# Token phase: the h1 staging buffer is dropped, and projections land in xn, are stored to DRAM from there and are normalised in place

A Trainium2 kernel in raw Bass, reviewed for correctness before it was run.

## The reference

~~~python
import numpy as np
import jax
import jax.numpy as jnp
def _softmax(x, axis=-1):
    return jax.nn.softmax(x, axis=axis)
def _gelu(x):
    return jax.nn.gelu(x, approximate=True)
def _silu(x):
    return jax.nn.silu(x)
def _sigmoid(x):
    return jax.nn.sigmoid(x)
def _layernorm(x, axis=-1, eps=1e-05):
    m = jnp.mean(x, axis=axis, keepdims=True)
    v = jnp.var(x, axis=axis, keepdims=True)
    return (x - m) / jnp.sqrt(v + eps)
def _scatter_add(tgt, idx, src, axis=0):
    return tgt.at[idx].add(src)
def _segment_sum(src, seg, n):
    return jax.ops.segment_sum(src, seg, n)
kernel_name = 'mk_audio_tower_d1_tok_audfeat1024_r4_acee5c'
def setup_inputs(seed: int=0):
    np.random.seed(seed)
    _w = jnp.asarray
    def _rec_inputs():
        import jax
        import jax.numpy as jnp
        _rk = jax.random.key(seed)
        x = -0.000125008 + 0.999885 * jax.random.normal(jax.random.fold_in(_rk, 1), (128, 125, 256), jnp.float32)
        return x
    x = _rec_inputs()
    def _L0_tok_setup():
        import jax, jax.numpy as jnp
        import numpy as np
        H = 32
        DECAY = 0.9
        key = jax.random.key(seed)
        ks = jax.random.split(key, 6)
        B, T, D = (8, 1024, 256)
        x = jax.random.normal(ks[0], (B, T, D), dtype=jnp.float32)
        s = 1.0 / np.sqrt(D)
        Wv = jax.random.normal(ks[1], (D, D), dtype=jnp.float32) * s
        bv = jax.random.normal(ks[2], (D,), dtype=jnp.float32) * s
        Wo = jax.random.normal(ks[3], (D, D), dtype=jnp.float32) * s
        bo = jax.random.normal(ks[4], (D,), dtype=jnp.float32) * s
        w = jnp.asarray(DECAY ** np.arange(H), dtype=jnp.float32)
        decay_w = w / jnp.sum(w)
        return {'x': x, 'Wv': Wv, 'bv': bv, 'Wo': Wo, 'bo': bo, 'decay_w': decay_w}
    _L0_tok_all = _L0_tok_setup()
    _L0_tok_in = {k: v for k, v in _L0_tok_all.items() if k in ('Wv', 'bv', 'Wo', 'bo', 'decay_w')}
    del _L0_tok_all
    def _L0_attn_setup():
        import jax, jax.numpy as jnp
        import numpy as np
        import math
        H = 256
        NHALF = 32
        B = 4
        L = 1024
        DT_MIN, DT_MAX = (0.001, 0.1)
        def _kernel(log_dt, log_A_real, A_imag, C, L_len):
            dt = jnp.exp(log_dt)
            A = -jnp.exp(log_A_real) + 1j * A_imag
            Cc = C[..., 0] + 1j * C[..., 1]
            dtA = A * dt[:, None]
            Cw = Cc * (jnp.exp(dtA) - 1.0) / A
            l = jnp.arange(L_len)
            vand = jnp.exp(dtA[..., None] * l)
            K = 2.0 * jnp.einsum('hn,hnl->hl', Cw, vand).real
            return K
        key = jax.random.key(seed)
        k_x, k_dt, k_c, k_d = jax.random.split(key, 4)
        x = jax.random.normal(k_x, (B, L, H), dtype=jnp.float32)
        log_dt = jax.random.uniform(k_dt, (H,), dtype=jnp.float32) * (math.log(DT_MAX) - math.log(DT_MIN)) + math.log(DT_MIN)
        log_A_real = jnp.log(0.5 * jnp.ones((H, NHALF), dtype=jnp.float32))
        A_imag = math.pi * jnp.broadcast_to(jnp.arange(NHALF, dtype=jnp.float32), (H, NHALF))
        C = jax.random.normal(k_c, (H, NHALF, 2), dtype=jnp.float32) / math.sqrt(NHALF)
        D = jax.random.normal(k_d, (H,), dtype=jnp.float32)
        return {'x': x, 'log_dt': log_dt, 'log_A_real': log_A_real, 'A_imag': A_imag, 'C': C, 'D': D}
    _L0_attn_all = _L0_attn_setup()
    _L0_attn_in = {k: v for k, v in _L0_attn_all.items() if k in ('log_dt', 'log_A_real', 'A_imag', 'C', 'D')}
    del _L0_attn_all
    def _L0_ffn_setup():
        import jax, jax.numpy as jnp
        import numpy as np
        N_EMBD = 256
        N_EXPERTS = 8
        TOP_K = 2
        CAPACITY_FACTOR = 1.25
        key = jax.random.key(seed)
        ks = jax.random.split(key, 8)
        B, T, C, E, H = (8, 512, N_EMBD, N_EXPERTS, 4 * N_EMBD)
        w = lambda k, shape: jax.random.normal(k, shape, jnp.float32) * 0.02
        return {'x': jax.random.normal(ks[0], (B, T, C), jnp.float32), 'rW1': w(ks[1], (C, H)), 'rb1': jnp.zeros((H,), jnp.float32), 'rW2': w(ks[2], (H, H)), 'rb2': jnp.zeros((H,), jnp.float32), 'rW3': w(ks[3], (H, E)), 'rb3': jnp.zeros((E,), jnp.float32), 'eW1': w(ks[4], (E, C, H)), 'eb1': jnp.zeros((E, H), jnp.float32), 'eW2': w(ks[5], (E, H, C)), 'eb2': jnp.zeros((E, C), jnp.float32)}
    _L0_ffn_all = _L0_ffn_setup()
    _L0_ffn_in = {k: v for k, v in _L0_ffn_all.items() if k in ('rW1', 'rb1', 'rW2', 'rb2', 'rW3', 'rb3', 'eW1', 'eb1', 'eW2', 'eb2')}
    del _L0_ffn_all
    return {'x': x, 'L0_tok_Wv': _L0_tok_in['Wv'], 'L0_tok_bv': _L0_tok_in['bv'], 'L0_tok_Wo': _L0_tok_in['Wo'], 'L0_tok_bo': _L0_tok_in['bo'], 'L0_tok_decay_w': _L0_tok_in['decay_w'], 'L0_attn_log_dt': _L0_attn_in['log_dt'], 'L0_attn_log_A_real': _L0_attn_in['log_A_real'], 'L0_attn_A_imag': _L0_attn_in['A_imag'], 'L0_attn_C': _L0_attn_in['C'], 'L0_attn_D': _L0_attn_in['D'], 'L0_ffn_rW1': _L0_ffn_in['rW1'], 'L0_ffn_rb1': _L0_ffn_in['rb1'], 'L0_ffn_rW2': _L0_ffn_in['rW2'], 'L0_ffn_rb2': _L0_ffn_in['rb2'], 'L0_ffn_rW3': _L0_ffn_in['rW3'], 'L0_ffn_rb3': _L0_ffn_in['rb3'], 'L0_ffn_eW1': _L0_ffn_in['eW1'], 'L0_ffn_eb1': _L0_ffn_in['eb1'], 'L0_ffn_eW2': _L0_ffn_in['eW2'], 'L0_ffn_eb2': _L0_ffn_in['eb2']}
def reference(x, L0_tok_Wv, L0_tok_bv, L0_tok_Wo, L0_tok_bo, L0_tok_decay_w, L0_attn_log_dt, L0_attn_log_A_real, L0_attn_A_imag, L0_attn_C, L0_attn_D, L0_ffn_rW1, L0_ffn_rb1, L0_ffn_rW2, L0_ffn_rb2, L0_ffn_rW3, L0_ffn_rb3, L0_ffn_eW1, L0_ffn_eb1, L0_ffn_eW2, L0_ffn_eb2):
    import jax
    import jax.numpy as jnp
    def _L0_tok_ref(x, Wv, bv, Wo, bo, decay_w):
        import jax, jax.numpy as jnp
        import numpy as np
        H = 32
        DECAY = 0.9
        B, T, D = x.shape
        Hlen = decay_w.shape[0]
        x_pad = jnp.pad(x, ((0, 0), (Hlen, 0), (0, 0)))
        kernel = jnp.broadcast_to(decay_w[:, None, None], (Hlen, 1, D))
        s = jax.lax.conv_general_dilated(x_pad, kernel, window_strides=(1,), padding='VALID', dimension_numbers=('NWC', 'WIO', 'NWC'), feature_group_count=D)
        attended = s @ Wv.T + bv * jnp.sum(decay_w)
        return attended @ Wo.T + bo
    def _L0_attn_ref(x, log_dt, log_A_real, A_imag, C, D):
        import jax, jax.numpy as jnp
        import numpy as np
        import math
        H = 256
        NHALF = 32
        B = 4
        L = 1024
        DT_MIN, DT_MAX = (0.001, 0.1)
        def _kernel(log_dt, log_A_real, A_imag, C, L_len):
            dt = jnp.exp(log_dt)
            A = -jnp.exp(log_A_real) + 1j * A_imag
            Cc = C[..., 0] + 1j * C[..., 1]
            dtA = A * dt[:, None]
            Cw = Cc * (jnp.exp(dtA) - 1.0) / A
            l = jnp.arange(L_len)
            vand = jnp.exp(dtA[..., None] * l)
            K = 2.0 * jnp.einsum('hn,hnl->hl', Cw, vand).real
            return K
        xt = jnp.swapaxes(x, -1, -2)
        Lc = xt.shape[-1]
        K = _kernel(log_dt, log_A_real, A_imag, C, Lc)
        n = 2 * Lc
        Kf = jnp.fft.rfft(K.astype(jnp.float32), n=n)
        xf = jnp.fft.rfft(xt.astype(jnp.float32), n=n)
        y = jnp.fft.irfft(xf * Kf, n=n)[..., :Lc]
        y = y + xt * D[:, None]
        return jnp.swapaxes(y, -1, -2).astype(x.dtype)
    def _L0_ffn_ref(x, rW1, rb1, rW2, rb2, rW3, rb3, eW1, eb1, eW2, eb2):
        import jax, jax.numpy as jnp
        import numpy as np
        N_EMBD = 256
        N_EXPERTS = 8
        TOP_K = 2
        CAPACITY_FACTOR = 1.25
        B, T, C = x.shape
        E = rb3.shape[0]
        k = TOP_K
        capacity = int(T / E * CAPACITY_FACTOR)
        h = jax.nn.relu(x @ rW1 + rb1)
        h = jax.nn.relu(h @ rW2 + rb2)
        scales = jax.nn.softmax(h @ rW3 + rb3, axis=-1)
        topk_scales, topk_experts = jax.lax.top_k(scales, k)
        e_flat = topk_experts.reshape(B, T * k)
        onehot = jax.nn.one_hot(e_flat, E, dtype=jnp.int32)
        pos_excl = jnp.cumsum(onehot, axis=1) - onehot
        pos = jnp.take_along_axis(pos_excl, e_flat[..., None], axis=-1)[..., 0]
        keep = pos < capacity
        pos_c = jnp.where(keep, pos, capacity)
        b_idx = jnp.broadcast_to(jnp.arange(B)[:, None], (B, T * k))
        x_rep = jnp.repeat(x, k, axis=1)
        dispatched = jnp.zeros((E, B, capacity, C), x.dtype)
        dispatched = dispatched.at[e_flat, b_idx, pos_c].set(jnp.where(keep[..., None], x_rep, 0.0), mode='drop')
        hh = jax.nn.relu(jnp.einsum('ebnc,ech->ebnh', dispatched, eW1) + eb1[:, None, None, :])
        eout = jnp.einsum('ebnh,ehc->ebnc', hh, eW2) + eb2[:, None, None, :]
        gathered = eout[e_flat, b_idx, pos_c]
        gathered = jnp.where(keep[..., None], gathered, 0.0).reshape(B, T, k, C)
        out = jnp.sum(topk_scales[..., None] * gathered, axis=2)
        return out
    h = _L0_tok_ref(x, L0_tok_Wv, L0_tok_bv, L0_tok_Wo, L0_tok_bo, L0_tok_decay_w)
    h = h + _L0_attn_ref(_layernorm(h, axis=-1), L0_attn_log_dt, L0_attn_log_A_real, L0_attn_A_imag, L0_attn_C, L0_attn_D)
    h = h + _L0_ffn_ref(_layernorm(h, axis=-1), L0_ffn_rW1, L0_ffn_rb1, L0_ffn_rW2, L0_ffn_rb2, L0_ffn_rW3, L0_ffn_rb3, L0_ffn_eW1, L0_ffn_eb1, L0_ffn_eW2, L0_ffn_eb2)
    return h
_drawn_inputs = setup_inputs
def setup_inputs(seed=0):
    import zlib
    import numpy as np
    out = dict(_drawn_inputs(seed))
    spreads = {'L0_attn_log_A_real': (-0.6931471824645996, 0.6),
     'L0_ffn_rb1': (0.0, 0.601),
     'L0_ffn_rb2': (0.0, 0.441),
     'L0_ffn_rb3': (0.0, 0.49),
     'L0_ffn_eb1': (0.0, 0.8),
     'L0_ffn_eb2': (0.0, 0.703)}
    factors = {'L0_ffn_rW1': 3.397,
     'L0_ffn_rW2': 3.206,
     'L0_ffn_rW3': 3.06,
     'L0_ffn_eW1': 4.029,
     'L0_ffn_eW2': 3.139}
    for name, (base, spread) in spreads.items():
        noise = np.random.default_rng([zlib.crc32(name.encode()), seed]).standard_normal(out[name].shape)
        drawn = base * np.exp(spread * noise) if base else spread * noise
        out[name] = jnp.asarray(drawn.astype(out[name].dtype))
    for name, factor in factors.items():
        out[name] = (out[name] * factor).astype(out[name].dtype)
    return out
~~~

## The kernel before

This version passed the check below.

Parts that the change does not touch are left out, as marked.

~~~python
from contextlib import ExitStack
import concourse.bass as bass
from concourse import mybir
F32 = mybir.dt.float32
F32R = mybir.dt.float32r
BF16 = mybir.dt.bfloat16
I32 = mybir.dt.int32
ALU = mybir.AluOpType
ACT = mybir.ActivationFunctionType
AX = mybir.AxisListType.X
P = 128
B, TIN, C = 128, 125, 256
T = TIN + 1
TAPS = 32
NM = 32
CC = C // P
HID = 1024
HC = HID // P
E = 8
CAP = int(T / E * 1.25)
SL = E * CAP
HSL = SL // 2
EPS = 1e-5
GB = 4
NG = B // GB
GT = GB * T
PAIRS = B // 2
STEP = 4
TURNS = PAIRS // STEP
LPAD = 256
HANKEL = 32
HANKEL_SLOTS = 4
# ... lines 33 to 35 left out
ROUND = 12582912.0
TWO_PI = 6.283185307179586
# ... lines 38 to 40 left out
PI_BELOW = 3.1415925
def wait(eng, sem, value):
    if isinstance(value, int) and value <= 0:
        return
    eng.wait_ge(sem, value)
# ... lines 46 to 81 left out
RSTD_STEPS = 2 + 3 * 3
def load_hankel(eng, scratch, hankel, i, s):
    n = HANKEL // HANKEL_SLOTS
    rows = bass.AP(scratch["kern"].tensor, (i * HANKEL + s * n) * LPAD, [[1, T], [LPAD, n], [1, P]])
    eng.dma_start(hankel["rows"][:, s * n:(s + 1) * n, :], rows).then_inc(hankel["loaded"][s], 16)
def phase_tokens(nc, A, scratch, xn, hankel):
    h1_dram, kern_dram, taps_dram = scratch["h1"], scratch["kern"], scratch["taps"]
    with ExitStack() as ctx:
        def sb(name, shape, dt=F32):
            return ctx.enter_context(nc.sbuf_tensor(name, shape, dt))
        def sem(name):
            return ctx.enter_context(nc.semaphore(name))
        ident = sb("a_ident", [P, P])
        ones = sb("a_ones", [P, P])
        tap_row = sb("tap_row", [1, LPAD])
        tap_all = sb("tap_all", [P, TAPS])
        tap_sum = sb("tap_sum", [P, 1])
        conv_rev = sb("conv_rev", [TIN, T])
        conv = sb("conv", [TIN, T])
        wv = sb("wv", [P, CC, C])
        wo = sb("wo", [P, CC, C])
        woT = sb("woT", [P, CC, C])
        bv = sb("bv", [P, CC])
        bv_sum = sb("bv_sum", [P, CC])
        bv_rows = sb("bv_rows", [P, CC, T])
        bo_row = sb("bo_row", [1, C])
        PART = 32
        sel_f32 = sb("sel_f32", [2 * PART, T])
        sel = sb("sel", [2 * PART, T], F32R)
        bias = sb("bias", [2 * PART, 2, C], F32R)
        w_hi = sb("w_hi", [P, CC, C], F32R)
        w_lo = sb("w_lo", [P, CC, C], F32R)
        x_in = sb("x_in", [TIN, STEP, 2, C])
        s_hi = sb("s_hi", [P, STEP, 2 * CC * T], F32R)
        s_lo = sb("s_lo", [P, STEP, 2 * CC * T], F32R)
        h1 = sb("h1", [T, STEP, 2, C])
        stats = sb("stats", [T, 2 * STEP, 6])
        mv = sb("mv", [T, 2 * STEP, 2])
        var = sb("var", [T, 2 * STEP])
        rstd = sb("rstd", [T, 2 * STEP])
        newton = sb("newton", [T, 2 * STEP])
        shift = sb("shift", [T, 2 * STEP])
        far_space = ExitStack()
        def far(name, shape, dt=F32):
            return far_space.enter_context(nc.sbuf_tensor(name, shape, dt, side="right"))
        logs = far("logs", [P, 2 + CC * NM])
        exps = far("exps", [P, 2 + CC * NM])
        a_im = far("a_im", [P, CC, NM])
        c_in = far("c_in", [P, CC, NM, 2])
        d_skip = far("d_skip", [P, CC])
        s0 = far("s0", [P, 2 + CC * NM])
        s1 = far("s1", [P, 2 + CC * NM])
        s2 = far("s2", [P, 2 + CC * NM])
        s3 = far("s3", [P, 2 + CC * NM], I32)
        g = {n: far("g_" + n, [P, CC, NM]) for n in
             ("are", "xr", "yi", "mag", "sin", "cos", "zr", "zi", "den", "ir", "ii", "cr", "ci", "t", "u")}
        NA, NB = 8, 16
        vr = far("vr", [P, CC, NB, NM])
        vi = far("vi", [P, CC, NB, NM])
        ur = far("ur", [P, CC, NA, NM])
# ... lines 142 to 145 left out
        AH = NA // 4
# ... lines 147 to 150 left out
        hankel["rows"] = hankel["space"].enter_context(nc.sbuf_tensor("rows_in", [T, HANKEL, P], F32, side="right"))
        ps_s = [ctx.enter_context(nc.psum_tensor(f"ps_s{n}", [P, 512], F32)) for n in range(STEP)]
        ps_h = [ctx.enter_context(nc.psum_tensor(f"ps_h{n}", [P, 512], F32)) for n in range(STEP)]
        ps_w, ps_b = ps_h[0:CC], ps_h[CC]
        consts_made = sem("consts_made")
        taps_in = sem("taps_in")
# ... lines 157 to 171 left out
        x_loaded = [sem(f"x_loaded{k}") for k in range(STEP)]
        h1_stored = [sem(f"h1_stored{k}") for k in range(STEP)]
        conv_done = sem("conv_done")
        s_hi_ready = sem("s_hi_ready")
        s_lo_ready = sem("s_lo_ready")
        proj_done = sem("proj_done")
        h1_ready = sem("h1_ready")
        stats_done = sem("stats_done")
        aggr_done = sem("aggr_done")
        rstd_chain = sem("rstd_chain")
        norm_ready = sem("norm_ready")
        norm_done = sem("norm_done")
        sel_made = sem("sel_made")
        passed_act = sem("a_passed_act")
        passed_dve = sem("a_passed_dve")
        def load_x(sp, u, k):
            for t in (slice(0, 112), slice(112, TIN)):
                sp.dma_start(x_in[t, k], A["x"][bass.ds(2 * u, 2), t].rearrange("b t c -> t b c"))\
                  .then_inc(x_loaded[k], 16)
        block = ctx.enter_context(nc.Block())
        @block.sync
        def _(sp):
            sp.dma_start(wo[:], A["L0_tok_Wo"].rearrange("(k p) n -> p k n", p=P)).then_inc(weights_in, 16)
            sp.dma_start(wv[:], A["L0_tok_Wv"].rearrange("(k p) n -> p k n", p=P)).then_inc(weights_in, 16)
            sp.dma_start(bo_row[:], A["L0_tok_bo"].rearrange("(a n) -> a n", a=1)).then_inc(weights_in, 16)
            sp.dma_start(tap_all[:], bass.AP(A["L0_tok_decay_w"].tensor, 0, [[0, P], [1, TAPS]]))\
              .then_inc(weights_in, 16)
            for k in range(STEP):
                load_x(sp, k, k)
            def turn(i, load=True, store=True):
                if load:
                    for k in range(STEP):
                        wait(sp, conv_done, i * STEP + k + 1)
                        load_x(sp, (i + 1) * STEP + k, k)
                if store:
                    for k in range(STEP):
                        v = (i - 1) * STEP + k
                        wait(sp, h1_ready, v + 1)
                        sp.dma_start(h1_dram[:, bass.ds(2 * v, 2), :], h1[:, k]).then_inc(h1_stored[k], 16)
            turn(0, store=False)
            with sp.Fori(1, TURNS - 1) as i:
                turn(i)
            sp.wait_ge(kern_out, 16)
            for s in range(HANKEL_SLOTS):
                load_hankel(sp, scratch, hankel, 0, s)
            turn(TURNS - 1, load=False)
            turn(TURNS, load=False)
            for k in range(STEP):
                sp.wait_ge(h1_stored[k], 16 * TURNS)
        @block.gpsimd
        def _(pool):
            pool.memset(tap_row[:], 0.0).then_inc(consts_made, 1)
            pool.memset(ident[:], 0.0).then_inc(setup_pool, 1)
            pool.memset(ones[:], 1.0).then_inc(consts_made, 1)
            pool.memset(sel_f32[:], 0.0).then_inc(sel_made, 1)
            pool.wait_ge(setup_pool, 1)
            pool.affine_select(out=ident[:], in_=ident[:], compare_op=ALU.not_equal, fill=1.0, base=0,
                               pattern=[[-1, P]], channel_multiplier=1).then_inc(consts_made, 1)
            pool.wait_ge(consts_made, 3)
            for n in range(2):
                pool.wait_ge(sel_made, n + 1)
                pool.memset(sel_f32[PART * n:PART * n + 1, :], 1.0).then_inc(sel_made, 1)
            pool.wait_ge(sel_made, 3)
# ... lines 235 to 294 left out
            pool.dma_start(kern_dram.rearrange("(c p) l -> p c l", p=P)[:, :, 0:T + P],
                           kern[:, :, P - T:2 * P]).then_inc(kern_out, 16)
        @block.scalar
        def _(act):
            act.dma_start(bv[:], A["L0_tok_bv"].rearrange("(c p) -> p c", p=P),
                          allow_slow_non_contiguous=True).then_inc(weights_in, 16)
            act.wait_ge(consts_made, 1)
            act.dma_start(tap_row[0:1, TIN - TAPS:TIN], A["L0_tok_decay_w"].rearrange("(a n) -> a n", a=1))\
               .then_inc(taps_in, 16)
            act.wait_ge(taps_in, 16)
            act.dma_start(taps_dram, tap_row[:]).then_inc(taps_out, 16)
            act.wait_ge(taps_out, 16)
            act.dma_start(conv_rev[:], bass.AP(taps_dram.tensor, 0, [[1, TIN], [1, T]])).then_inc(conv_in, 16)
            act.dma_start(logs[:, 0:2], A["L0_attn_log_dt"].rearrange("(c p) -> p c", p=P),
                          allow_slow_non_contiguous=True).then_inc(modes_in, 16)
            act.dma_start(logs[:, 2:2 + CC * NM].rearrange("p (c n) -> p c n", c=CC),
                          A["L0_attn_log_A_real"].rearrange("(c p) n -> p c n", p=P)).then_inc(modes_in, 16)
            act.dma_start(a_im[:], A["L0_attn_A_imag"].rearrange("(c p) n -> p c n", p=P)).then_inc(modes_in, 16)
            act.dma_start(c_in[:], A["L0_attn_C"].rearrange("(c p) n r -> p c n r", p=P)).then_inc(modes_in, 16)
            act.dma_start(d_skip[:], A["L0_attn_D"].rearrange("(c p) -> p c", p=P),
                          allow_slow_non_contiguous=True).then_inc(modes_in, 16)
            def normalise(i, k):
                if k == 0:
                    wait_apart(act, norm_ready, i + 1, passed_act)
                for j in range(2):
                    n = 2 * k + j
                    act.activation(xn[:, bass.ds(2 * (i * STEP + k) + j, 1), :].rearrange("p o c -> p (o c)"),
                                   h1[:, k, j], ACT.Identity, bias=shift[:, n:n + 1], scale=rstd[:, n:n + 1])\
                       .then_inc(norm_done, 1)
            def turn(i, conv=True, proj=True, norm=True):
                if conv:
                    for k in range(STEP):
                        u = i * STEP + k
                        act.wait_ge(conv_done, u + 1)
                        wait(act, proj_done, u - STEP + 1)
                        act.activation(s_hi[:, k], ps_s[k][:, 0:2 * CC * T], ACT.Copy).then_inc(s_hi_ready, 1)
                if norm:
                    normalise(i - 2, 0)
                for k in range(STEP):
                    if norm and k + 1 < STEP:
                        normalise(i - 2, k + 1)
                    if proj:
                        v = (i - 1) * STEP + k
                        act.wait_ge(proj_done, v + 1)
                        wait(act, norm_done, 2 * (v - STEP + 1))
                        wait(act, h1_stored[k], 16 * (i - 1))
                        act.copy(h1[:, k], ps_h[k][0:T, :].rearrange("p (b c) -> p b c", b=2)).then_inc(h1_ready, 1)
            turn(0, proj=False, norm=False)
            act.wait_ge(angles_ready, 1)
            act.activation(g["sin"][:], g["yi"][:], ACT.Sin).then_inc(sines_ready, 1)
            act.activation(g["cos"][:], g["t"][:], ACT.Sin).then_inc(sines_ready, 1)
            turn(1, norm=False)
            with act.Fori(2, TURNS) as i:
                turn(i)
            turn(TURNS, conv=False)
            turn(TURNS + 1, conv=False, proj=False)
        @block.vector
        def _(dve):
            ch = Chain(dve, setup)
            dve.wait_ge(weights_in, 80)
            ch.step(dve.reduce_sum(tap_sum[:], tap_all[:], AX))
            ch.step(dve.tensor_scalar(bv_sum[:], bv[:], tap_sum[:, 0:1], None, ALU.mult))
            dve.wait_ge(consts_made, 3)
            for c in range(CC):
                ch.step(dve.tensor_scalar(bv_rows[:, c, :], ones[:, 0:T], bv_sum[:, c:c + 1], None, ALU.mult))
            dve.wait_ge(woT_done, 1)
            for c in range(CC):
                dve.tensor_copy(woT[:, c, :], ps_w[c][:, 0:C]).then_inc(woT_copied, 1)
            dve.wait_ge(conv_in, 16)
            dve.tensor_copy(conv[:], conv_rev[:, ::-1]).then_inc(weights_ready, 1)
            dve.wait_ge(w_done, 1)
# ... lines 366 to 369 left out
            for j in range(2):
                ch.step(dve.tensor_copy(bias[:, j], ps_b[0:2 * PART, 0:C]))
            for j in range(2):
                low = slice(PART, 2 * PART)
                ins = dve.tensor_tensor(bias[low, j], ps_b[low, 0:C], bias[low, j].bitcast(F32), ALU.subtract)
            ins.then_inc(weights_ready, 1)
            m = {n: x[:].rearrange("p c n -> p (c n)") for n, x in g.items()}
# ... lines 377 to 410 left out
                ch.step(dve.tensor_tensor(m["den"], m["den"], m["t"], ALU.subtract))
                ch.step(dve.tensor_tensor(m["u"], m["mag"], m["ii"], ALU.mult))
                ch.step(dve.tensor_tensor(m["t"], m["zi"], m["ir"], ALU.mult))
                ch.step(dve.tensor_tensor(m["u"], m["u"], m["t"], ALU.add))
                c_re = c_in[:].rearrange("p c n r -> p (c n) r")[:, :, 0]
                c_im = c_in[:].rearrange("p c n r -> p (c n) r")[:, :, 1]
                ch.step(dve.tensor_tensor(m["cr"], m["den"], c_re, ALU.mult))
                ch.step(dve.tensor_tensor(m["t"], m["u"], c_im, ALU.mult))
                ch.step(dve.tensor_tensor(m["cr"], m["cr"], m["t"], ALU.subtract))
                ch.step(dve.tensor_scalar(m["cr"], m["cr"], 2.0, None, ALU.mult))
                ch.step(dve.tensor_tensor(m["ci"], m["den"], c_im, ALU.mult))
                ch.step(dve.tensor_tensor(m["t"], m["u"], c_re, ALU.mult))
                ch.step(dve.tensor_tensor(m["ci"], m["ci"], m["t"], ALU.add))
                dve.tensor_scalar(m["ci"], m["ci"], 2.0, None, ALU.mult).then_inc(modes_ready, 1)
            def turn(i, conv=True, proj=True):
                if conv:
                    for k in range(STEP):
                        u = i * STEP + k
                        dve.wait_ge(s_hi_ready, u + 1)
                        dve.tensor_tensor(s_lo[:, k], ps_s[k][:, 0:2 * CC * T], s_hi[:, k].bitcast(F32),
                                          ALU.subtract).then_inc(s_lo_ready, 1)
                if proj:
                    for k in range(STEP):
                        v = (i - 1) * STEP + k
                        dve.wait_ge(h1_ready, v + 1)
                        for j in range(2):
                            dve.bn_stats(stats[:, 2 * k + j, :], h1[:, k, j]).then_inc(stats_done, 1)
                    v = (i - 1) * STEP
                    wait_apart(dve, stats_done, 2 * (v + STEP), passed_dve)
                    for n in range(2 * STEP):
                        dve.bn_aggr(mv[:, n, :], stats[:, n, :]).then_inc(aggr_done, 1)
                    dve.wait_ge(aggr_done, 2 * (v + STEP))
                    wait(dve, norm_done, 2 * v)
                    ch = Chain(dve, rstd_chain, (i - 1) * RSTD_STEPS)
                    rstd_steps(ch, dve, mv[:, :, 1], var[:], rstd[:], newton[:])
                    dve.scalar_tensor_tensor(shift[:], mv[:, :, 0], -1.0, rstd[:], ALU.mult, ALU.mult)\
                       .then_inc(norm_ready, 1)
            turn(0, proj=False)
            angles()
            turn(1)
            modes()
            with dve.Fori(2, TURNS) as i:
                turn(i)
            turn(TURNS, conv=False)
        @block.tensor
        def _(pe):
            pe.wait_ge(consts_made, 3)
            pe.wait_ge(weights_in, 80)
            for m in range(CC):
                for e in range(CC):
                    last = pe.transpose(ps_w[m][:, e * P:(e + 1) * P], wo[:, e, m * P:(m + 1) * P], ident[:])
# ... lines 462 to 471 left out
            pe.wait_ge(weights_ready, 2)
            def turn(i, conv_=True, proj=True):
                if conv_:
                    for k in range(STEP):
# ... lines 476 to 483 left out
                        last.then_inc(conv_done, 1)
                if proj:
                    for k in range(STEP):
                        v = (i - 1) * STEP + k
                        wait(pe, s_lo_ready, v + 1)
                        wait(pe, h1_ready, v - STEP + 1)
                        pe.matmul(ps_h[k][0:T, :], sel[:], bias[:].rearrange("p b c -> p (b c)"), start=True, stop=False)
                        for j in range(2):
                            for c in range(CC):
                                n = (j * CC + c) * T
                                last = matmul3(pe, ps_h[k][0:T, j * C:(j + 1) * C], s_hi[:, k, n:n + T],
                                               s_lo[:, k, n:n + T], w_hi[:, c, :], w_lo[:, c, :], False,
                                               j == 1 and c == CC - 1)
                        last.then_inc(proj_done, 1)
            turn(0, proj=False)
            turn(1)
            with pe.Fori(2, TURNS) as i:
                turn(i)
            turn(TURNS, conv_=False)
def phase_states(nc, A, scratch, xn, hankel, raw1):
    CH = 4
    UNITS = 8
    TURNS_B = C // (CH * UNITS)
    LD = 2
    SLOTS = UNITS // LD
    assert UNITS * CH == HANKEL and SLOTS == HANKEL_SLOTS
    y_dram, rows_in, toep_loaded = scratch["y"], hankel["rows"], hankel["loaded"]
    with ExitStack() as ctx:
        toep = ctx.enter_context(nc.sbuf_tensor("toep", [T, UNITS * CH, T], F32))
        ps = [ctx.enter_context(nc.psum_tensor(f"ps_y{n}", [P, CH, P], F32)) for n in range(UNITS)]
        toep_ready = ctx.enter_context(nc.semaphore("toep_ready"))
        y_done = ctx.enter_context(nc.semaphore("y_done"))
        y_ready = ctx.enter_context(nc.semaphore("y_ready"))
        y_stored = ctx.enter_context(nc.semaphore("y_stored"))
        raw_in = ctx.enter_context(nc.semaphore("raw_in"))
        passed_dve = ctx.enter_context(nc.semaphore("b_passed_dve"))
        block = ctx.enter_context(nc.Block())
        def store_y(eng, half):
            c = slice(half * P, (half + 1) * P)
            for n in range(4):
                b = slice(n * B // 4, (n + 1) * B // 4)
                eng.dma_start(y_dram[:, b, c], xn[:, b, c]).then_inc(y_stored, 16)
        @block.sync
        def _(sp):
# ... lines 528 to 539 left out
        def _(dve):
            def turn(i):
                for s in range(SLOTS):
                    dve.wait_ge(toep_loaded[s], 16 * (i + 1))
                    wait_apart(dve, y_done, (i - 1) * UNITS + (s + 1) * LD, passed_dve)
                    h = slice(s * LD * CH, (s + 1) * LD * CH)
                    dve.tensor_copy(toep[:, h, :], rows_in[:, h, T - 1::-1]).then_inc(toep_ready, 1)
# ... lines 547 to 550 left out
        def _(pe):
            def turn(i):
                for n in range(UNITS):
# ... lines 554 to 556 left out
                    for c in range(CH):
                        h = (i * UNITS + n) * CH + c
                        last = pe.matmul(ps[n][0:T, c, :], toep[:, n * CH + c, :], xn[:, :, bass.ds(h, 1)].rearrange("p b o -> p (b o)"),
                                         start=True, stop=True)
                    last.then_inc(y_done, 1)
# ... lines 562 to 565 left out
        def _(act):
            def turn(i):
                for n in range(UNITS):
                    h = (i * UNITS + n) * CH
                    act.wait_ge(y_done, i * UNITS + n + 1)
                    act.copy(xn[:, :, bass.ds(h, CH)], ps[n][0:T].rearrange("p h b -> p b h")).then_inc(y_ready, 1)
            turn(0)
            with act.Fori(1, TURNS_B // 2) as i:
# ... lines 574 to 578 left out
def phase_router(nc, A, scratch, w, raw, place, gate):
    h1_dram, y_dram, h2_dram, rows_dram = scratch["h1"], scratch["y"], scratch["h2"], scratch["rows"]
    NT = HC
    RELU = 4
    MM = 4
    with ExitStack() as ctx:
        def sb(name, shape, dt=F32, side="left"):
            return ctx.enter_context(nc.sbuf_tensor(name, shape, dt, side=side))
        def sem(name):
            return ctx.enter_context(nc.semaphore(name))
        h1 = sb("c_h1", [T, GB, C])
        y = sb("c_y", [T, GB, C])
        h2 = sb("c_h2", [T, GB, C])
        x2 = sb("c_x2", [T, GB, C])
        x2_part = [sb(f"x2_part{n}", [T, GB, C], BF16) for n in range(3)]
        x2_rest = sb("x2_rest", [T, GB, C])
        stats = sb("c_stats", [T, GB, 6])
        mv = sb("c_mv", [T, GB, 2])
        var = sb("c_var", [T, GB])
        rstd = sb("c_rstd", [T, GB])
        newton = sb("c_newton", [T, GB])
        shift = sb("c_shift", [T, GB])
        xT_hi = sb("xT_hi", [P, CC, GT], F32R)
        xT_lo = sb("xT_lo", [P, CC, GT], F32R)
# ... lines 603 to 621 left out
        ps_m = [ctx.enter_context(nc.psum_tensor(f"ps_m{n}", [P, 512], F32)) for n in range(MM)]
        ps_x = [ctx.enter_context(nc.psum_tensor(f"ps_x{n}", [P, 512], F32)) for n in range(3)]
        ps_l = ps_x[2]
        ps_r = ctx.enter_context(nc.psum_tensor("ps_r", [P, 512], F32))
# ... lines 626 to 630 left out
        h2_stored = sem("c_h2_stored")
        stats_done = sem("c_stats_done")
        aggr_done = sem("c_aggr_done")
        prep_chain = sem("prep_chain")
        norm_ready = sem("c_norm_ready")
        norm_done = sem("c_norm_done")
        part0_ready = sem("part0_ready")
        rest_ready = sem("rest_ready")
# ... lines 639 to 659 left out
        rows_stored = sem("rows_stored")
        passed_dve = sem("c_passed_dve")
        passed_pe = sem("c_passed_pe")
        small_in = sem("small_in")
# ... lines 664 to 671 left out
        TILES = 2 * NT
        ROUTE_STEPS = 19
        PIECES = GB * CC
# ... lines 675 to 690 left out
        def _(sp):
            def load(g):
                wait(sp, h2_ready, g)
                sp.dma_start(h1[:], h1_dram[:, bass.ds(g * GB, GB), :]).then_inc(h1_in, 16)
                sp.dma_start(y[:], y_dram[:, bass.ds(g * GB, GB), :]).then_inc(y_in, 16)
            def store_h2(g):
                wait(sp, h2_ready, g + 1)
                sp.dma_start(h2_dram[:, bass.ds(g * GB, GB), :], h2[:]).then_inc(h2_stored, 16)
            def store_rows(g):
                wait(sp, rows_copied, PIECES * (g + 1))
                sp.dma_start(rows_dram[:, :, bass.ds(g * GB * CAP, GB * CAP)],
                             rows[:].rearrange("p c e b s -> p (c e) (b s)")).then_inc(rows_stored, 16)
            load(0)
# ... lines 704 to 706 left out
            for name, dst in (("L0_ffn_rb1", w["rb1"]), ("L0_ffn_rb2", w["rb2"])):
                sp.dma_start(dst[:], A[name].rearrange("(k p) -> p k", p=P),
                             allow_slow_non_contiguous=True).then_inc(small_in, 16)
            sp.dma_start(w["rb3"][:], bass.AP(A["L0_ffn_rb3"].tensor, 0, [[0, P], [1, E]])).then_inc(small_in, 16)
            store_h2(0)
            load(1)
# ... lines 713 to 744 left out
        def _(act):
            def norm(g):
                wait(act, norm_ready, g + 1)
                wait(act, rest_ready, g)
                wait(act, xT_done, g)
                for b in range(GB):
                    act.activation(x2[:, b], h2[:, b], ACT.Identity, bias=shift[:, b:b + 1], scale=rstd[:, b:b + 1])\
                       .then_inc(norm_done, 1)
            def copy_xT(g):
                wait(act, xT_done, g + 1)
                for c in range(CC):
                    act.copy(xT_hi[:, c], ps_x[c][:, 0:GT]).then_inc(xT_hi_ready, 1)
            def relus(g, layer, tiles):
                bias = w["rb1"] if layer == 0 else w["rb2"]
                for t in tiles:
                    n = g * TILES + layer * NT + t
                    act.wait_ge(tile_done, n + 1)
                    wait(act, lo_ready, n - RELU + 1)
                    act.activation(relu[:, t % RELU], ps_m[t % MM][:, 0:GT], ACT.Relu,
                                   bias=bias[:, t:t + 1]).then_inc(relu_done, 1)
            def copy_logT(g):
                wait(act, logT_done, g + 1)
                act.copy(logT[:], ps_l[0:2 * E, 0:GT]).then_inc(logT_copied, 1)
            def exps(g):
                wait(act, exp_ready, g + 1)
                act.activation(ex[:], logit[:], ACT.Exp).then_inc(exp_done, 1)
            def copy_rows(g):
                wait(act, rows_done, g + 1)
                wait(act, rows_stored, 16 * g)
                for n in range(PIECES):
                    act.copy(rows[:, n // GB, :, n % GB, :], bank_of(n).rearrange("p (e s) -> p e s", e=E))\
                       .then_inc(rows_copied, 1)
            def part0(g):
                wait(act, rows_done, g)
                wait(act, norm_done, GB * (g + 1))
                act.copy(x2_part[0][:], x2[:]).then_inc(part0_ready, 1)
            def part1(g):
                wait(act, rest_ready, g + 1)
                act.copy(x2_part[1][:], x2_rest[:]).then_inc(part1_ready, 1)
            def turn(g, route=True, prep=True):
                relus(g, 0, range(NT))
# ... lines 786 to 795 left out
                if prep:
                    norm(g + 1)
                part1(g)
                relus(g, 1, [5])
# ... lines 800 to 802 left out
            def w2_high(chunks):
                for k in chunks:
                    act.wait_ge(raw2_in[k], 16)
                    act.copy(w["w2_hi"][:, k], raw["w2"][:, k]).then_inc(hi_done, 1)
            def before():
                act.copy(w["w1_hi"][:], raw["w1"][:]).then_inc(hi_done, 1)
                w2_high(range(3))
                norm(0)
                copy_xT(0)
                w2_high(range(3, HC))
                act.wait_ge(small_in, 64)
                act.copy(w["w3"][:, :, 0:E], raw3[:]).then_inc(hi_done, 1)
                act.wait_ge(w1_ready, 1)
            def after():
# ... lines 817 to 821 left out
        def _(dve):
            def stats_of(g):
                wait(dve, h1_in, 16 * (g + 1))
                wait(dve, y_in, 16 * (g + 1))
                wait(dve, h2_stored, 16 * g)
                wait(dve, norm_done, GB * g)
                dve.tensor_tensor(h2[:], h1[:], y[:], ALU.add).then_inc(h2_ready, 1)
                wait(dve, h2_ready, g + 1)
                for b in range(GB):
                    dve.bn_stats(stats[:, b, :], h2[:, b]).then_inc(stats_done, 1)
                wait_apart(dve, stats_done, GB * (g + 1), passed_dve)
                for b in range(GB):
                    dve.bn_aggr(mv[:, b, :], stats[:, b, :]).then_inc(aggr_done, 1)
                wait(dve, aggr_done, GB * (g + 1))
                ch = Chain(dve, prep_chain, g * RSTD_STEPS)
# ... lines 837 to 939 left out
        def _(pe):
            def transpose_x2(g):
                wait(pe, norm_done, GB * (g + 1))
                wait(pe, rows_copied, PIECES * (g - 1))
                wait(pe, xT_ready, CC * g)
# ... lines 945 to 1023 left out
def phase_experts(nc, A, scratch, w):
    rows_dram, out_dram = scratch["rows"], scratch["slots"]
    SPT = 4
    TPE = -(-CAP // SPT)
    MM = 4
    RELU = 4
    N = SPT * B
# ... lines 1031 to 1033 left out
    with ExitStack() as ctx:
        def sb(name, shape, dt=F32):
            return ctx.enter_context(nc.sbuf_tensor(name, shape, dt))
        def sem(name):
            return ctx.enter_context(nc.semaphore(name))
# ... lines 1039 to 1054 left out
        ps_m = [ctx.enter_context(nc.psum_tensor(f"ps_d{n}", [P, 512], F32)) for n in range(MM)]
        ps_o = [ctx.enter_context(nc.psum_tensor(f"ps_o{n}", [P, 512], F32)) for n in range(SPT)]
# ... lines 1057 to 1088 left out
        def _(sp):
# ... lines 1090 to 1095 left out
            def load_b2(e, q):
                sp.dma_start(b2[:, q], A["L0_ffn_eb2"][bass.ds(e, 1)].to_broadcast((P, C))).then_inc(b2_in[q], 16)
            def load_rows(e):
                wait(sp, x_ready, TPE * e)
# ... lines 1100 to 1166 left out
        def _(act):
            for c in range(CC):
                act.wait_ge(first_in[c], 16)
                act.copy(w1_hi[0][:, c], w1_raw[:, c]).then_inc(first_hi, 1)
            act.wait_ge(b1_done, 1)
            act.copy(b1[:], ps_m[0][:, 0:E * HC]).then_inc(b1_ready, 1)
            act.wait_ge(rows_in, 16)
            for c in range(CC):
                act.copy(x_hi[0][:, c].rearrange("p (s b) -> p s b", s=SPT), first_tile(c)).then_inc(first_hi, 1)
            act.wait_ge(first_in[CC], 16)
            act.copy(w2_hi[0][:], w2_raw[:]).then_inc(first_hi, 1)
            act.wait_ge(b1_ready, 1)
            def turn(i, first=False, last=False):
                for q in range(2):
                    for j in range(TPE):
                        e, n = 2 * i + q, slots_of(j) * B
                        for t in range(HC):
                            m = (e * TPE + j) * HC + t
                            act.wait_ge(tile_done, m + 1)
                            wait_apart(act, lo_ready, m - RELU + 1, passed_act)
                            act.activation(relu[:, t % RELU, 0:n], ps_m[t % MM][:, 0:n], ACT.Relu,
                                           bias=b1[:, bass.ds(e * HC + t, 1)]).then_inc(relu_done, 1)
            in_turns(act, turn)
        @block.vector
# ... lines 1191 to 1228 left out
        def _(pe):
# ... lines 1230 to 1232 left out
            def layer1(e, j, q):
                n, s = slots_of(j) * B, (q * TPE + j) % 2
                wait(pe, x_ready, e * TPE + j + 1)
                if j == 0:
                    wait(pe, w_ready, 1 if isinstance(e, int) and e == 0 else 2 * (e + 1))
                for t in range(HC):
                    m = (e * TPE + j) * HC + t
# ... lines 1240 to 1270 left out
def phase_combine(nc, scratch, w, place, gate, result):
    h2_dram, slots_dram = scratch["h2"], scratch["slots"]
    STEP_E = 4
    TURNS_E = NG // STEP_E
    with ExitStack() as ctx:
        def sb(name, shape, dt=F32):
            return ctx.enter_context(nc.sbuf_tensor(name, shape, dt))
        def sem(name):
            return ctx.enter_context(nc.semaphore(name))
# ... lines 1280 to 1285 left out
        ps_t = [[ctx.enter_context(nc.psum_tensor(f"ps_t{n}{h}", [P, 512], F32)) for h in range(2)] for n in range(2)]
        ps_c = [[ctx.enter_context(nc.psum_tensor(f"ps_c{n}{h}", [P, 512], F32)) for h in range(2)] for n in range(2)]
# ... lines 1288 to 1304 left out
        def _(sp):
            def load(g, k):
                for h in range(2):
                    rows = slots_dram[h * HSL:(h + 1) * HSL, bass.ds(g * GB, GB), :].rearrange("s b c -> s (b c)")
                    sp.dma_start(slots[:, k, h], rows).then_inc(slots_in[k], 16)
                sp.dma_start(h2[:, k], h2_dram[:, bass.ds(g * GB, GB), :]).then_inc(h2_in[k], 16)
            for k in range(STEP_E):
                load(k, k)
# ... lines 1313 to 1368 left out
        def _(act):
            def turn(i):
                for k in range(STEP_E):
# ... lines 1372 to 1374 left out
                    for h in range(2):
                        act.copy(mixT[:, k, h], ps_t[k % 2][h][0:HSL, 0:GT]).then_inc(mixT_ready, 1)
            turn(0)
            with act.Fori(1, TURNS_E) as i:
# ... lines 1379 to 1407 left out
def build(nc, A, result):
    scratch = {
        "taps": nc.dram_tensor("taps_scratch", (1, LPAD), F32).ap(),
        "kern": nc.dram_tensor("kern_scratch", (C, LPAD), F32).ap(),
        "h1": nc.dram_tensor("h1_scratch", (T, B, C), F32).ap(),
        "y": nc.dram_tensor("y_scratch", (T, B, C), F32).ap(),
        "h2": nc.dram_tensor("h2_scratch", (T, B, C), F32).ap(),
        "rows": nc.dram_tensor("rows_scratch", (P, CC * E, B * CAP), F32).ap(),
        "slots": nc.dram_tensor("slots_scratch", (SL, B, C), F32).ap(),
    }
    with ExitStack() as ctx:
        def sb(name, shape, dt=F32):
            return ctx.enter_context(nc.sbuf_tensor(name, shape, dt))
        far_space = ExitStack()
        hankel = {"space": far_space, "loaded": [ctx.enter_context(nc.semaphore(f"toep_loaded{n}"))
                                                 for n in range(HANKEL_SLOTS)]}
        with nc.sbuf_tensor("xn", [T, B, C], F32) as xn:
            phase_tokens(nc, A, scratch, xn, hankel)
            raw = {"w1": far_space.enter_context(nc.sbuf_tensor("raw_w1", [P, CC, HID], F32, side="right"))}
            phase_states(nc, A, scratch, xn, hankel, raw["w1"])
            raw["w2"] = far_space.enter_context(nc.sbuf_tensor("raw_w2", [P, HC, HID], F32, side="right"))
# ... lines 1429 to 1433 left out
        with ExitStack() as router:
            def rsb(name, shape, dt=F32R):
                return router.enter_context(nc.sbuf_tensor(name, shape, dt))
# ... lines 1437 to 1443 left out
_INS = ["x", "L0_tok_Wv", "L0_tok_bv", "L0_tok_Wo", "L0_tok_bo", "L0_tok_decay_w", "L0_attn_log_dt",
        "L0_attn_log_A_real", "L0_attn_A_imag", "L0_attn_C", "L0_attn_D", "L0_ffn_rW1", "L0_ffn_rb1", "L0_ffn_rW2",
        "L0_ffn_rb2", "L0_ffn_rW3", "L0_ffn_rb3", "L0_ffn_eW1", "L0_ffn_eb1", "L0_ffn_eW2", "L0_ffn_eb2"]
def kernel(**inputs):
# ... lines 1448 to 1452 left out
    for name in _INS:
        a = _np.ascontiguousarray(inputs[name])
        arrays[f"in_{name}"] = a
        args[name] = nc.dram_tensor(f"in_{name}", a.shape, mybir.dt.from_np(a.dtype), kind="ExternalInput").ap()
    result = nc.dram_tensor("result", (B, T, C), F32, kind="ExternalOutput").ap()
# ... lines 1458 to 1461 left out
~~~

## The change

The token phase stops staging each projected pair in a separate four-slot `h1` tile and writes it straight into its final place in `xn`. The DMA to `h1_dram`, the `bn_stats` reads and the normalising activation all work on that slice, and the activation overwrites it in place once the store has finished. This frees 8 KiB per partition and removes the slot-reuse waits before each PSUM evacuation. ScalarE can then evacuate `ps_h` first and normalise the previous group one step behind.

~~~diff
--- before.py
+++ after.py
@@ -113,9 +113,9 @@
         w_lo = sb("w_lo", [P, CC, C], F32R)
         x_in = sb("x_in", [TIN, STEP, 2, C])
         s_hi = sb("s_hi", [P, STEP, 2 * CC * T], F32R)
         s_lo = sb("s_lo", [P, STEP, 2 * CC * T], F32R)
-        h1 = sb("h1", [T, STEP, 2, C])
+        h1 = xn
         stats = sb("stats", [T, 2 * STEP, 6])
         mv = sb("mv", [T, 2 * STEP, 2])
         var = sb("var", [T, 2 * STEP])
         rstd = sb("rstd", [T, 2 * STEP])
@@ -206,9 +206,10 @@
                 if store:
                     for k in range(STEP):
                         v = (i - 1) * STEP + k
                         wait(sp, h1_ready, v + 1)
-                        sp.dma_start(h1_dram[:, bass.ds(2 * v, 2), :], h1[:, k]).then_inc(h1_stored[k], 16)
+                        sp.dma_start(h1_dram[:, bass.ds(2 * v, 2), :], h1[:, bass.ds(2 * v, 2), :])\
+                          .then_inc(h1_stored[k], 16)
             turn(0, store=False)
             with sp.Fori(1, TURNS - 1) as i:
                 turn(i)
             sp.wait_ge(kern_out, 16)
@@ -315,31 +316,29 @@
                           allow_slow_non_contiguous=True).then_inc(modes_in, 16)
             def normalise(i, k):
                 if k == 0:
                     wait_apart(act, norm_ready, i + 1, passed_act)
+                wait_apart(act, h1_stored[k], 16 * (i + 1), passed_act)
                 for j in range(2):
                     n = 2 * k + j
-                    act.activation(xn[:, bass.ds(2 * (i * STEP + k) + j, 1), :].rearrange("p o c -> p (o c)"),
-                                   h1[:, k, j], ACT.Identity, bias=shift[:, n:n + 1], scale=rstd[:, n:n + 1])\
+                    b = xn[:, bass.ds(2 * (i * STEP + k) + j, 1), :].rearrange("p o c -> p (o c)")
+                    act.activation(b, b, ACT.Identity, bias=shift[:, n:n + 1], scale=rstd[:, n:n + 1])\
                        .then_inc(norm_done, 1)
             def turn(i, conv=True, proj=True, norm=True):
                 if conv:
                     for k in range(STEP):
                         u = i * STEP + k
                         act.wait_ge(conv_done, u + 1)
                         wait(act, proj_done, u - STEP + 1)
                         act.activation(s_hi[:, k], ps_s[k][:, 0:2 * CC * T], ACT.Copy).then_inc(s_hi_ready, 1)
-                if norm:
-                    normalise(i - 2, 0)
-                for k in range(STEP):
-                    if norm and k + 1 < STEP:
-                        normalise(i - 2, k + 1)
-                    if proj:
+                for k in range(STEP + 1):
+                    if proj and k < STEP:
                         v = (i - 1) * STEP + k
-                        act.wait_ge(proj_done, v + 1)
-                        wait(act, norm_done, 2 * (v - STEP + 1))
-                        wait(act, h1_stored[k], 16 * (i - 1))
-                        act.copy(h1[:, k], ps_h[k][0:T, :].rearrange("p (b c) -> p b c", b=2)).then_inc(h1_ready, 1)
+                        wait_apart(act, proj_done, v + 1, passed_act)
+                        act.copy(h1[:, bass.ds(2 * v, 2), :], ps_h[k][0:T, :].rearrange("p (b c) -> p b c", b=2))\
+                           .then_inc(h1_ready, 1)
+                    if norm and k > 0:
+                        normalise(i - 2, k - 1)
             turn(0, proj=False, norm=False)
             act.wait_ge(angles_ready, 1)
             act.activation(g["sin"][:], g["yi"][:], ACT.Sin).then_inc(sines_ready, 1)
             act.activation(g["cos"][:], g["t"][:], ACT.Sin).then_inc(sines_ready, 1)
@@ -431,11 +430,12 @@
                                           ALU.subtract).then_inc(s_lo_ready, 1)
                 if proj:
                     for k in range(STEP):
                         v = (i - 1) * STEP + k
-                        dve.wait_ge(h1_ready, v + 1)
+                        wait_apart(dve, h1_ready, v + 1, passed_dve)
                         for j in range(2):
-                            dve.bn_stats(stats[:, 2 * k + j, :], h1[:, k, j]).then_inc(stats_done, 1)
+                            b = h1[:, bass.ds(2 * v + j, 1), :].rearrange("p o c -> p (o c)")
+                            dve.bn_stats(stats[:, 2 * k + j, :], b).then_inc(stats_done, 1)
                     v = (i - 1) * STEP
                     wait_apart(dve, stats_done, 2 * (v + STEP), passed_dve)
                     for n in range(2 * STEP):
                         dve.bn_aggr(mv[:, n, :], stats[:, n, :]).then_inc(aggr_done, 1)
~~~

## The check

The check is the build for the chip, then a run in the instruction-level simulator with its race detector on. The run must end, and the outputs must be finite and agree with the reference within bounds. The ways it can end:

A. it passes
B. a data race: two accesses to the same memory (SBUF, PSUM or DRAM) that nothing orders, a PSUM bank conflict among them
C. a semaphore race: a wait that different increments can meet, or an increment or clear that is not ordered with a wait and can change what the wait sees
D. deadlock or hang: instructions wait on each other for ever, whether the build finds the cycle, the simulator stops, or the run times out
E. NaN or inf turns up in an output or on the way
F. wrong values: finite, but they differ from the reference by more than the check allows
G. a read of memory that was never written or still holds another tile's data, or an access out of bounds
H. the build refuses the kernel: no space, an operand or instruction that the hardware rules do not allow, or a check of the builder such as low-precision accumulation
I. the chip stops the program with an error

## The review, before the run

Constants: `B` = 128, `PAIRS` = 64, `STEP` = 4, `TURNS` = 16. Write (g,k) for pair k of group g, so v = 4g + k. In turn i ScalarE copies group i-1 and normalises group i-2.

**Memory order on xn.**
- Each pair owns its slice `xn[:, 2v:2v+2, :]`, written once by `act.copy` and once by the in-place activation. No slot is reused, so dropping the old slot-reuse waits leaves no hazard on the copy's write.
- The store reads after `wait(sp, h1_ready, v + 1)`. `bn_stats` reads after `wait_apart(dve, h1_ready, v + 1, passed_dve)`.
- The in-place write follows the `bn_stats` reads through `stats_done`, `aggr_done`, the rstd chain and `norm_ready`. The same path orders ScalarE's own copy before its later read.
- The in-place write must follow the store's read. Only `wait_apart(act, h1_stored[k], 16 * (i + 1), passed_act)` orders these two.

**h1_stored[k], the least trusted place.** Store (g,k) raises the count from 16g to 16(g+1), so the target value is right if only that DMA can be pending. The old code ensured this: `wait(act, h1_stored[k], 16 * (i - 1))` stood before the copy of (i-1,k). Store (g,k) had therefore landed before `h1_ready` could release store (g+1,k).

That wait is gone, and the order on ScalarE has changed. Turn g+2 now runs copy(g+1,0), copy(g+1,1), norm(g,0), copy(g+1,2), norm(g,1), copy(g+1,3), norm(g,2), norm(g,3). Every norm(g,k) comes after copy(g+1,k).

Take k = 0, g = 0, turn 2:
- copy(1,0) raises `h1_ready` to 5.
- SP may then issue store (1,0) on `h1_stored[0]`. SP itself waits on no `h1_stored` before the end of the phase.
- ScalarE then does copy(1,1) and waits `h1_stored[0] >= 16`.
- Nothing says store (0,0) has finished when store (1,0) starts, so up to 32 increments can be in flight against a wait for 16. Eight from each DMA would satisfy it.

The Trainium skill, "DMA: Bandwidth & Descriptors", describes this case. DMAs issued from one engine do not complete in FIFO order, and two in flight on one semaphore can fill the count for each other. The wait then no longer proves that store (0,0) has read its slice before the activation overwrites it.

In practice a whole turn separates the two stores, so the values would very likely be right. A happens-before detector does not rely on that. The kernel already uses one semaphore per slot (`x_loaded`, `h1_stored`, `toep_loaded`) for DMAs issued on one queue, which suggests queue order is not accepted as completion order. The pattern recurs for every k from turn 2 through turn 16.

**Other semaphores.**
- `norm_ready`: one per DVE turn, waited as i+1 at k = 0. Safe.
- `norm_done`: eight per group. DVE waits 2v before rewriting `rstd` and `shift`. Safe.
- `proj_done` and `h1_ready`: one per pair, in engine order. PE still waits `v - STEP + 1` before reusing `ps_h[k]`. Safe.

**Deadlock.** norm(i-2) needs DVE turn i-1 and SP turn i-1, neither of which needs ScalarE turn i. SP pauses on `kern_out` before storing group 14, but ScalarE already depended on that store before. No cycle found.

**Bounds and shapes.** The last pair is v = 63, slice 126:128 of 128. The copy is [126, 2, 256] on both sides. The `TURNS` and `TURNS + 1` epilogues cover groups 14 and 15.

**Build.** Space shrinks. Register offsets now appear on the DMA's SBUF source and on the `bn_stats` input. The code already uses register offsets on `xn`, so a refusal is unlikely. The body of `wait_apart` is not shown; its existing uses suggest a standalone wait.

**Numerics.** The formula and operands are unchanged. In and out are the identical slice of one activation.

Chances: A 0.27, B 0.05, C 0.58, D 0.02, E 0.005, F 0.015, G 0.01, H 0.045, I 0.005.

Forecast: C

## The result

The version failed with a semaphore race.

~~~text
SemaphoreRace: SP (I-168) increments semaphore 125:h1_stored0 from 16 to 32 and is not ordered after Activation (I-654)'s wait for it >= 16, which can be met by SP (I-168) (incremented it to 16) and also by this update: on hardware the wait may pass after either.
~~~

## The repair

A later version passed the same check. Against the failing version:

~~~diff
--- before.py
+++ after.py
@@ -311,32 +311,33 @@
             act.dma_start(logs[:, 2:2 + CC * NM].rearrange("p (c n) -> p c n", c=CC),
                           A["L0_attn_log_A_real"].rearrange("(c p) n -> p c n", p=P)).then_inc(modes_in, 16)
             act.dma_start(a_im[:], A["L0_attn_A_imag"].rearrange("(c p) n -> p c n", p=P)).then_inc(modes_in, 16)
             act.dma_start(c_in[:], A["L0_attn_C"].rearrange("(c p) n r -> p c n r", p=P)).then_inc(modes_in, 16)
             act.dma_start(d_skip[:], A["L0_attn_D"].rearrange("(c p) -> p c", p=P),
                           allow_slow_non_contiguous=True).then_inc(modes_in, 16)
             def normalise(i, k):
                 if k == 0:
                     wait_apart(act, norm_ready, i + 1, passed_act)
-                wait_apart(act, h1_stored[k], 16 * (i + 1), passed_act)
                 for j in range(2):
                     n = 2 * k + j
                     b = xn[:, bass.ds(2 * (i * STEP + k) + j, 1), :].rearrange("p o c -> p (o c)")
                     act.activation(b, b, ACT.Identity, bias=shift[:, n:n + 1], scale=rstd[:, n:n + 1])\
                        .then_inc(norm_done, 1)
             def turn(i, conv=True, proj=True, norm=True):
                 if conv:
                     for k in range(STEP):
                         u = i * STEP + k
                         act.wait_ge(conv_done, u + 1)
                         wait(act, proj_done, u - STEP + 1)
                         act.activation(s_hi[:, k], ps_s[k][:, 0:2 * CC * T], ACT.Copy).then_inc(s_hi_ready, 1)
                 for k in range(STEP + 1):
+                    if norm and k < STEP:
+                        wait_apart(act, h1_stored[k], 16 * (i - 1), passed_act)
                     if proj and k < STEP:
                         v = (i - 1) * STEP + k
                         wait_apart(act, proj_done, v + 1, passed_act)
                         act.copy(h1[:, bass.ds(2 * v, 2), :], ps_h[k][0:T, :].rearrange("p (b c) -> p b c", b=2))\
                            .then_inc(h1_ready, 1)
                     if norm and k > 0:
                         normalise(i - 2, k - 1)
             turn(0, proj=False, norm=False)
             act.wait_ge(angles_ready, 1)
~~~

## Which parts matter

Each of these was run through the same check:

- only the part of the repair at lines 320 to 320 (from `wait_apart(act, h1_stored[k], 16 * (i + 1), passed_act)`) of the failing version: failed with a data race ("RaceCondition: Single-core race (core 0) / WRITE(xn) without proper synchronization with prior op READ(xn) that updates h1_stored0 to 16, but this WRITE only waited on h1_stored0 >= 0. The prior op is SDMA packets on HWDGE queue of SP (qSPDynamicHW) engines 0,1,2,3,4,5,6,7,8,9,10,11,12,13 (#28 on engine 0). / Prior Instruction I-168 :  SP DMACopy out=[dt.float32@h1_scratch_set:R[SP_tmp_164][[32768, 126], [1, 512]], R64[SP_bcreg1_lo:SP_bcreg1_hi]] in=[dt.float32@xn_set:R[SP_tmp_166][[32768, 126], [1, 512]], R64[SP_bcreg1_lo:SP_bcreg1_hi]] queue=qSPDynamic")
- only the part of the repair at lines 334 to 334 (from `if proj and k < STEP:`) of the failing version: passed the check

## Why

**The fault.** Three pieces of the change combine.
- The old `wait(act, h1_stored[k], 16 * (i - 1))` before the copy of group i-1 was removed.
- A wait on the same semaphore now stands in `normalise`: `wait_apart(act, h1_stored[k], 16 * (i + 1), passed_act)`.
- The loop `for k in range(STEP + 1)` runs the copy of pair k, then `normalise(i - 2, k - 1)` in the same trip. In a turn that does both, each normalise therefore follows the copy of the next group's pair with the same k.

**The order of events, for k = 0.** In ScalarE's turn 2 the copies handle group 1 and `normalise` handles group 0.
1. The first copy has v = (2-1)·4+0 = 4. Its increment takes `h1_ready` to 5.
2. SP's store in its trip i = 2 has the same v = 4 and waits `h1_ready` >= 5. It is then free to issue. SP waits on no `h1_stored` until the end of its block.
3. ScalarE makes the second copy, then enters `normalise(0, 0)` and waits `h1_stored[0]` >= 16·(0+1) = 16.

SP's trip i = 1 stored pair 0 and takes the semaphore from 0 to 16. Trip i = 2 stores pair 4 and takes it from 16 to 32. Both come from one instruction in the SP loop body, so the message names I-168 twice. Nothing orders the second update after the wait for 16, so either update can contribute to meeting it.

**The part that cures it.** The added lines are `if norm and k < STEP:` with `wait_apart(act, h1_stored[k], 16 * (i - 1), passed_act)`, placed before the copy. In turn 2 the target is again 16·(2-1) = 16. Only the place differs.

ScalarE now sees the store of group i-2 complete before it makes the copy that raises `h1_ready`. SP cannot issue the next store on that semaphore until then, so at most one store per `h1_stored[k]` is pending. The in-place write comes later on ScalarE, so it also follows the store's read. This is a real ordering, not a silenced check. Alone, this part passed.

The guard is `norm`, not `proj`, because the last turn normalises group 15 without a copy. That turn waits 16·16 = 256, the final count.

**The part that does not.** Deleting the wait inside `normalise` is cleanup. Alone, it failed with a data race: a write of `xn` against the store's read of `xn`, with the write having "only waited on h1_stored0 >= 0". So some wait on the store is needed, and the failing version had the right value in the wrong place. With the early wait in place, the leftover one is redundant and did no harm in the run.

The move of `h1` into `xn`, the new slices and the `wait_apart` forms on `proj_done` and `h1_ready` stay in the passing version, so none of them is the fault.

**Another possible cure (not run).** In the old order, pair k was normalised before the next group's pair k was copied. With the failing version's wait inside `normalise`, that order would also put the wait before the copy.

**Not settled.** The message names `h1_stored0` only. By the code, k = 1 to 3 have the same shape, but no run shows them reported. No run shows whether any value came out wrong. Why the checker accepts the leftover wait is not shown; presumably its value has already been established by the earlier one.

## On a chip

It could do harm. The Trainium skill, "DMA: Bandwidth & Descriptors", says that two DMAs in flight on one semaphore can fill the count for each other, and that an HWDGE DMA on k engines posts 16 − k at once; with the 14 engines the data-race message lists, the second store adds 2 immediately, so the wait for 16 could pass with two engines of the first store unfinished before the second store has landed any data, and with more unfinished as the second store's own engines post theirs, and the activation could then overwrite `xn` bytes before they reach `h1_dram`. In the loop about a turn of work separates the two stores, which should make the window narrow there. But SP waits for `kern_out` before storing group 14; if that wait is long, the copies of pairs 60 and 61 can already be done, and the stores of groups 14 and 15 for k = 0 and 1 can then be issued close together. No run on a chip is shown.

## The review in hindsight

The forecast was right. The deciding step was to write out ScalarE's order in one turn, "copy(g+1,0), copy(g+1,1), norm(g,0)", and to observe that "Every norm(g,k) comes after copy(g+1,k)". Set beside the removed wait and the fact that "SP itself waits on no `h1_stored` before the end of the phase", this gave two pending stores on one semaphore and a wait for 16, which the message confirms for `h1_stored0`.

The review also saw that the old pre-copy wait had kept the stores one at a time, and that is the place where the repair puts the wait back.

"Eight from each DMA would satisfy it" is a possible split, but not the only one. The store covers 126 partitions, so by the skill's rule it runs on 14 engines, and the sequencer posts the other 2 increments at once. The second store needs to land no data to help meet the wait.

## What to carry to other kernels

When a slot-reuse wait looks unnecessary because the slot is gone, check what else it ordered: it may have been the only thing keeping two DMAs from being in flight on one semaphore. Where a wait is meant to prove that one DMA has landed while later DMAs use the same semaphore, check that it, or another wait for that DMA, is ordered before the next of them is issued; the right target value only in a later place is not enough. When work on an engine is reordered, redo this check for every semaphore whose wait moved past a releasing instruction.
